# A change to a kernel

A Trainium2 kernel in raw Bass. Each change is traced through the code before it is run; then its result is given, and at the end why.

## The inputs

From the reference program:

~~~python
kernel_name = 'mk_sandwich_d1_jaxref_r8_95e8ee'
~~~

The reference program's inputs, by name, type and shape:

~~~text
L0_attn_hidden_size: float32 [4, 512, 512]
L0_attn_Wq_c: float32 [192, 512]
L0_attn_bq_c: float32 [192]
L0_attn_Wq_up: float32 [6144, 192]
L0_attn_bq_up: float32 [6144]
L0_attn_Wkv_c: float32 [128, 512]
L0_attn_bkv_c: float32 [128]
L0_attn_Wkv_up: float32 [8192, 64]
L0_attn_bkv_up: float32 [8192]
L0_attn_Wo: float32 [512, 128]
L0_attn_bo: float32 [512]
L0_ffn_w1: float32 [1376, 512]
L0_ffn_w2: float32 [1376, 512]
L0_ffn_w3: float32 [512, 1376]
~~~

## The kernel

This version passes the check below. Parts that the changes do not touch are left out, as marked.

~~~python
from contextlib import ExitStack
import numpy as np
import concourse.bass as bass
from concourse import mybir
F32 = mybir.dt.float32
F32R = mybir.dt.float32r
ALU = mybir.AluOpType
ACT = mybir.ActivationFunctionType
AX_X = mybir.AxisListType.X
P = 128
B, S, H = 4, 512, 512
TOK = B * S
NT = TOK // P
TB = S // P
HT = H // P
NH = 32
QL, C, ROPE, NOPE, VD = 192, 64, 64, 128, 128
PAIRS = NH // 2
NP = B * PAIRS
SCALE = 1.0 / float(np.sqrt(NOPE + ROPE))
EPS = 1e-5
# ... lines 22 to 29 left out
NCH = -(-(W3_AT + W3_Q * F) // CH)
QCOLS = NCH * CH
LEAD = NCH - NP
assert LEAD == 2
_NF4 = np.array([-1.0, -0.6961928009986877, -0.5250730514526367, -0.39491748809814453, -0.28444138169288635,
                 -0.18477343022823334, -0.09105003625154495, 0.0, 0.07958029955625534, 0.16093020141124725,
                 0.24611230194568634, 0.33791524171829224, 0.44070982933044434, 0.5626170039176941,
                 0.7229568362236023, 1.0], dtype=np.float32)
BOUNDS = [float(v) for v in (_NF4[:-1] + _NF4[1:]) * np.float32(0.5)]
STEPS = [float(v) for v in _NF4[1:] - _NF4[:-1]]
# ... lines 40 to 45 stand in the diff
    if not (isinstance(value, int) and value <= 0):
        engine.wait_ge(semaphore, value)
def layout(nc):
# ... lines 49 to 59 left out
    kept = put(shared, [
        ("m_all", [P, NH, 2, 2, P], F32R),
        ("q_bias", [P, NH], F32),
        ("kv_hi", [P, TOK], F32R), ("kv_lo", [P, TOK], F32R),
        ("qa_hi", [P, TOK], F32R), ("qa_lo", [P, TOK], F32R),
        ("qb", [P, TOK], F32R),
    ])
    quant = put(kept, [
        ("w_in", [P, 2, CH], F32), ("w_n", [P, CH], F32), ("below", [P, NEG, CH], F32), ("above", [P, 2, CH], F32),
        ("w_neg", [P, CH], F32), ("w_pos", [P, 2, CH], F32), ("w_out", [P, 2, CH], F32), ("w_max", [P, 2, CH // BLK], F32),
        ("w_safe", [P, CH // BLK], F32), ("w_rcp", [P, CH // BLK], F32), ("minus1", [P, CH], F32),
    ])
    put(quant, [
        ("prob", [P, 8, S], F32), ("prob_t", [P, 2, 2, TB, S], F32),
        ("qe_hi", [P, 2, S], F32R), ("qe_lo", [P, 2, S], F32R),
        ("m_now", [P, 2, 2, 2, 2, P], F32R), ("wv_now", [P, 2, VD], F32), ("c_now", [P, 2, TB, C], F32),
        ("bias_now", [P, 2, 2], F32), ("ctx", [P, 2, S], F32),
        ("inv_sum", [P, 2, S], F32),
# ... lines 78 to 92 stand in the diff
        ("w2_hi", [P, HT, FP], F32R), ("w2_lo", [P, HT, FP], F32R),
        ("w3_hi", [P, FT, H], F32R), ("w3_lo", [P, FT, H], F32R),
    ])
    put(x1t_at, [
        ("x1t_hi", [P, HT, S], F32R), ("x1t_lo", [P, HT, S], F32R),
        ("x1", [P, 2, TB, H], F32), ("xn", [P, TB, H], F32), ("tmp", [P, 2, H], F32),
        ("gate", [P, S], F32), ("hid", [P, S], F32),
        ("h_hi", [P, 2, S], F32R), ("h_lo", [P, 2, S], F32R),
        ("wo", [P, H], F32), ("bo", [P, H], F32), ("o_now", [P, S], F32),
        ("st2", [P, TB, 6], F32), ("mv2", [P, TB, 2], F32), ("sd2", [P, TB], F32), ("rs2", [P, TB], F32),
        ("st3", [P, TB, 6], F32), ("mv3", [P, TB, 2], F32), ("sd3", [P, TB], F32), ("rs3", [P, TB], F32),
# ... lines 104 to 112 stand in the diff
    with ExitStack() as ctx:
        m = layout(nc)
        banks = ctx.enter_context(nc.psum_tensor("banks", [P, 8, 512], F32))
        inv_row = nc.dram_tensor("inv_row", (2, 2, P, TB), F32, kind="Internal").ap()
        c_rows = nc.dram_tensor("c_rows", (P, B, TB, C), F32, kind="Internal").ap()
        dq = nc.dram_tensor("dq", (P, QCOLS), F32, kind="Internal").ap()
        def sem(name):
            return ctx.enter_context(nc.semaphore(name))
        def bank(k):
            return banks[:, k, :]
# ... lines 123 to 137 stand in the diff
        m_loaded, c_loaded, wv_loaded = (
            [sem(f"{n}{u}") for u in range(2)] for n in ("m_loaded", "c_loaded", "wv_loaded"))
        q_psum, q_hi, q_split = sem("q_psum"), sem("q_hi"), sem("q_split")
        score_psum, max_done, exp_done, rcp_done = (
            sem(n) for n in ("score_psum", "max_done", "exp_done", "rcp_done"))
        inv_stored, inv_loaded = ([sem(f"{n}{u}") for u in range(2)] for n in ("inv_stored", "inv_loaded"))
        probt_psum, probt_done = sem("probt_psum"), sem("probt_done")
        ctx_psum, ctx_done, o_psum, o_added = sem("ctx_psum"), sem("ctx_done"), sem("o_psum"), sem("o_added")
        dq_loaded = [sem(f"dq_loaded{u}") for u in range(2)]
        wt_psum, wt_hi, wt_split = sem("wt_psum"), sem("wt_hi"), sem("wt_split")
        ffn_consts, x1_in, o_now_done, y_psum, y_done, fenced = (
            sem(n) for n in ("ffn_consts", "x1_in", "o_now_done", "y_psum", "y_done", "fenced"))
        ln_a_stat, ln_a_var, ln_a_std, ln_a_inv, ln_a_norm, x1_done, xn_done = (
            sem(n) for n in ("ln_a_stat", "ln_a_var", "ln_a_std", "ln_a_inv", "ln_a_norm", "x1_done", "xn_done"))
        ln_b_stat, ln_b_var, ln_b_std, ln_b_inv = (sem(n) for n in ("ln_b_stat", "ln_b_var", "ln_b_std", "ln_b_inv"))
        x1t_psum, x1t_hi_done, x1t_split = sem("x1t_psum"), sem("x1t_hi_done"), sem("x1t_split")
        gate_psum, up_psum, silu_done, hid_done, h_hi_done, h_split = (
            sem(n) for n in ("gate_psum", "up_psum", "silu_done", "hid_done", "h_hi_done", "h_split"))
        down_psum, out_read, out_done, stored = sem("down_psum"), sem("out_read"), sem("out_done"), sem("stored")
# ... lines 157 to 192 stand in the diff
                g = n % PAIRS
                sp.dma_start(m["m_now"][:, u, :, :, :, :].bitcast(F32),
                             m["m_all"][:, bass.ds(2 * g, 2), :, :, :].bitcast(F32)).then_inc(m_loaded[u], 16)
                sp.dma_start(m["bias_now"][:, u, :], m["q_bias"][:, bass.ds(2 * g, 2)]).then_inc(m_loaded[u], 16)
            def load_c(n, u, first=False):
                if not first:
                    sp.wait_ge(ctx_psum, n - 1)
                sp.dma_start(m["c_now"][:, u, :, :], c_rows[:, bass.ds(n // PAIRS, 1), :, :]).then_inc(c_loaded[u], 16)
            def load_wv(n, u, first=False):
# ... lines 202 to 216 stand in the diff
            def store_inv(n, u):
                sp.wait_ge(rcp_done, n + 1)
                sp.dma_start(inv_row[u].rearrange("s p t -> p s t"),
                             m["rinv"][:, u, :].rearrange("p (s t) -> p s t", s=2)).then_inc(inv_stored[u], 16)
            def load_inv(n, u):
                sp.wait_ge(inv_stored[u], 8 * (n - u) + 16)
                for s in range(2):
                    sp.dma_start(m["inv_sum"][s * C:(s + 1) * C, u, :],
                                 inv_row[u, s].rearrange("p t -> (p t)").partition_broadcast(C)).then_inc(inv_loaded[u], 16)
# ... lines 226 to 254 left out
            def load_x1(b):
                sp.dma_start(m["x1"][:, b % 2, :, :], x_batch[:, b, :, :]).then_inc(x1_in, 16)
            def load_dq(i, u):
                after(sp, wt_psum, 3 * i - 3)
                for k, at in ((0, W1_AT), (1, W2_AT)):
                    sp.dma_start(m["dq_in"][:, u, k, :], dq[:, bass.ds(at + i * H, H)]).then_inc(dq_loaded[u], 16)
                for q in range(W3_Q):
                    sp.dma_start(m["dq_in"][:, u, 2, q * P:(q + 1) * P],
                                 dq[:, bass.ds(W3_AT + q * F + i * P, P)]).then_inc(dq_loaded[u], 16)
# ... lines 264 to 272 left out
            for b in range(B):
# ... lines 274 to 276 left out
                if b + 2 < B:
                    load_x1(b + 2)
        @blk.tensor
        def _(pe):
            def three(o, lhs, rhs, first=True, last=True):
# ... lines 282 to 298 stand in the diff
                    for k in range(HT):
# ... lines 300 to 330 stand in the diff
                    pe.wait_ge(m_loaded[u], 16 * (n - u) + 32)
                if not (isinstance(j, int) and j == 0):
                    pe.wait_ge(q_split, j)
                tok = bass.ds((n // PAIRS) * S, S)
                w = m["m_now"]
                pe.matmul(bank(6), w[:, u, s, 0, 0, :], m["qa_lo"][:, tok], start=True, stop=False)
                pe.matmul(bank(6), w[:, u, s, 0, 1, :], m["qa_hi"][:, tok], start=False, stop=False)
                pe.matmul(bank(6), w[:, u, s, 1, 1, :], m["qb"][:, tok], start=False, stop=False)
                pe.matmul(bank(6), w[:, u, s, 1, 0, :], m["qb"][:, tok], start=False, stop=False)
                pe.matmul(bank(6), w[:, u, s, 0, 0, :], m["qa_hi"][:, tok], start=False, stop=True).then_inc(q_psum, 1)
# ... lines 341 to 358 left out
            def values(n, u):
                pe.wait_ge(ctx_done, n + 1)
                pe.wait_ge(wv_loaded[u], 8 * (n - u) + 16)
                pe.matmul(bank(7), m["wv_now"][:, u, :], m["ctx"][:, u, :], start=True, stop=True).then_inc(o_psum, 1)
            def step(n, u, first=False, last=False):
                for tau in range(8):
# ... lines 365 to 370 left out
                    tok = bass.ds((n // PAIRS) * S, S)
                    three(bank(t), (m["qe_hi"][:, s, t * P:(t + 1) * P], m["qe_lo"][:, s, t * P:(t + 1) * P]),
                          (m["kv_hi"][:, tok], m["kv_lo"][:, tok])).then_inc(score_psum, 1)
                    if not (first and tau < 4):
                        transposes(k - 4, (tau + 4) % 8)
                    if tau == 0:
                        queries(n, 1, u)
                    if tau == 1 and not (isinstance(n, int) and n < 2):
                        attend(n - 2, u, TB - 1)
                    if tau == 3 and not (isinstance(n, int) and n < 2):
                        values(n - 2, u)
                    if tau == 4 and not last:
# ... lines 383 to 392 stand in the diff
                for u in range(2):
                    step(2 * i + u, u)
            step(NP - 2, 0)
# ... lines 396 to 473 left out
            with pe.Fori(1, B - 1) as b:
                batch(b)
            batch(B - 1, True)
        @blk.scalar
# ... lines 478 to 522 stand in the diff
                    act.wait_ge(score_psum, 4 * j - 4)
                split_hi(m["qe_hi"][:, s, :], bank(6), bias=m["bias_now"][:, u, s:s + 1]).then_inc(q_hi, 1)
            def evacuate(n, tau, u):
                act.wait_ge(probt_psum, 8 * n + tau + 1)
                if tau == 0 and not (isinstance(n, int) and n < 2):
                    act.wait_ge(ctx_psum, n - 1)
                s, t = tau // 4, tau % 4
                act.activation(m["prob_t"][:, u, s, :, t * P:(t + 1) * P],
                               bank(4 + tau % 2).rearrange("p (j q) -> p j q", j=TB), ACT.Copy).then_inc(probt_done, 1)
            def step(n, u, first=False, last=False):
                for tau in range(8):
# ... lines 534 to 537 left out
                    if tau == 0 and not (isinstance(n, int) and n < 2):
                        act.wait_ge(rcp_done, n - 1)
                    if not first:
                        act.wait_ge(probt_psum, k - 7)
                    act.activation(m["prob"][:, tau, :], bank(tau % 4), ACT.Exp, bias=m["negmax"][:, tau:tau + 1],
                                   accum_out=m["rowsum"][:, u, tau:tau + 1]).then_inc(exp_done, 1)
                    if tau == 1:
# ... lines 545 to 552 stand in the diff
            with act.Fori(1, NP // 2 - 1) as i:
                for u in range(2):
# ... lines 555 to 562 left out
            act.wait_ge(bvs_done, 1)
            def sum_of_heads(b):
                after(act, y_psum, TB * b)
                act.activation(m["o_now"][:, :], m["osum"][:, bass.ds(b * S, S)], ACT.Identity,
                               bias=m["bv_sum"][:, 0:1]).then_inc(o_now_done, 1)
            def deviation(which, b, n):
# ... lines 569 to 571 left out
                act.activation(sd[:, :], mv[:, :, 1], ACT.Sqrt, bias=m["eps2"][:, 0:1]).then_inc(std, 1)
            def turned_hi(b, t):
# ... lines 574 to 576 left out
                split_hi(m["x1t_hi"][:, :, t * P:(t + 1) * P],
                         bank(2 + t % 2).rearrange("p (k q) -> p k q", k=HT)).then_inc(x1t_hi_done, 1)
            def weights_hi(i):
                for w, hi in ((0, m["w1_hi"]), (1, m["w2_hi"])):
                    act.wait_ge(wt_psum, 3 * i + w + 1)
                    split_hi(hi[:, :, bass.ds(i * P, P)],
                             bank(4 + w).rearrange("p (k q) -> p k q", k=HT)).then_inc(wt_hi, 1)
# ... lines 584 to 593 left out
            def batch(b, first=False, last=False):
                for i in range(FT):
# ... lines 596 to 603 left out
                    split_hi(m["h_hi"][:, i % 2, :], m["hid"][:, :]).then_inc(h_hi_done, 1)
# ... lines 605 to 620 left out
        def _(pool):
            def blocks(ap):
                return ap.rearrange("p (k e) -> p k e", e=BLK)
            def chunk(n, u):
                for i in range(NEG):
# ... lines 626 to 629 left out
                    pool.tensor_tensor(m["w_neg"][:, :], m["below"][:, i, :],
                                       m["minus1"][:, :] if i == 0 else m["w_neg"][:, :], ALU.add).then_inc(pool_step, 1)
                pool.wait_ge(pos_done, n + 1)
                pool.wait_ge(pool_step, (NEG + 1) * n + NEG)
                pool.tensor_tensor(m["w_neg"][:, :], m["w_neg"][:, :], m["w_pos"][:, u, :], ALU.add).then_inc(pool_step, 1)
                pool.wait_ge(pool_step, (NEG + 1) * n + NEG + 1)
                if not (isinstance(n, int) and n < 2):
                    pool.wait_ge(chunk_out[u], 8 * (n - u))
# ... lines 638 to 644 stand in the diff
                for u in range(2):
                    chunk(2 * i + u, u)
        @blk.vector
        def _(dve):
            def f32(ap):
                return ap.bitcast(F32)
            def split_lo(o, full, hi):
                return dve.tensor_tensor(o, full, f32(hi), ALU.subtract)
# ... lines 653 to 659 left out
            def chunk_guard(n, u):
                dve.wait_ge(scaled, 4 * n + 1)
                dve.scalar_tensor_tensor(out=m["w_safe"][:, :], in0=m["w_max"][:, u, :], scalar=0.0, in1=m["w_max"][:, u, :],
                                         op0=ALU.is_equal, op1=ALU.add).then_inc(scaled, 1)
            def chunk_reciprocal(n):
                dve.wait_ge(scaled, 4 * n + 2)
                dve.reciprocal(m["w_rcp"][:, :], m["w_safe"][:, :]).then_inc(scaled, 1)
            def chunk_scale(n, u):
                dve.wait_ge(scaled, 4 * n + 3)
                after(dve, pos_done, n)
                dve.tensor_tensor(blocks(m["w_n"][:, :]), blocks(m["w_in"][:, u, :]),
                                  m["w_rcp"][:, :].unsqueeze(2).to_broadcast((P, CH // BLK, BLK)),
                                  ALU.mult).then_inc(scaled, 1)
            def level(n, u, i):
# ... lines 674 to 681 left out
                dve.tensor_scalar(to, m["w_n"][:, :], BOUNDS[NEG + i], STEPS[NEG + i],
                                  ALU.is_gt, ALU.mult).then_inc(above_done, 1)
                if i < NEG:
                    after(dve, pool_step, (NEG + 1) * (n - 1) + i + 1)
                    dve.tensor_scalar(m["below"][:, i, :], m["w_n"][:, :], BOUNDS[i], STEPS[i],
                                      ALU.is_gt, ALU.mult).then_inc(below_done, 1)
                if i >= 1:
# ... lines 689 to 758 stand in the diff
                                         in1=f32(m["qe_hi"][:, s, :]), op0=ALU.add, op1=ALU.subtract).then_inc(q_split, 1)
            def invert(n, u):
                dve.wait_ge(exp_done, 8 * n + 8)
                dve.reciprocal(m["rinv"][:, u, :], m["rowsum"][:, u, :]).then_inc(rcp_done, 1)
            def normalise(n, u):
                dve.wait_ge(ctx_psum, n + 1)
                dve.wait_ge(inv_loaded[u], 16 * (n - u) + 32)
                dve.tensor_tensor(m["ctx"][:, u, :].rearrange("p (t q) -> p t q", t=TB),
                                  bank(7).rearrange("p (t q) -> p t q", t=TB),
                                  m["inv_sum"][:, u, :].rearrange("p (q t) -> p t q", t=TB), ALU.mult).then_inc(ctx_done, 1)
            def add_output(n):
                dve.wait_ge(o_psum, n + 1)
                o = m["osum"][:, bass.ds((n // PAIRS) * S, S)]
                dve.tensor_tensor(o, bank(7), o, ALU.add).then_inc(o_added, 1)
            LEVELS_AT = {1: (0,), 3: (1, 2), 4: (3,), 5: (4, 5), 6: (6,), 7: (7,)}
            assert sum(map(len, LEVELS_AT.values())) == POS
            def step(n, u, first=False, last=False):
                c = n + LEAD
                for tau in range(8):
# ... lines 778 to 781 left out
                    dve.tensor_reduce(m["negmax"][:, tau:tau + 1], bank(tau % 4), AX_X, ALU.max, negate=True).then_inc(max_done, 1)
                    if tau == 0:
                        chunk_max(c, u)
                        chunk_guard(c, u)
                        if not first:
# ... lines 787 to 804 stand in the diff
            with dve.Fori(1, NP // 2 - 1) as i:
                for u in range(2):
# ... lines 807 to 809 left out
            invert(NP - 1, 1)
            normalise(NP - 2, 0)
# ... lines 812 to 818 stand in the diff
            def aggregate(st, mv, stat, var, count):
                dve.wait_ge(stat, count)
                dve.memset(m["fence2"][:, :], 0.0)
                for t in range(TB):
                    last = dve.bn_aggr(st_mv(mv, t), st_mv(st, t))
# ... lines 824 to 826 left out
            def attention_row(b, t):
# ... lines 828 to 830 left out
                dve.tensor_tensor(rows("xn", t), bank(2 + t % 2), m["bo"][:, :], ALU.add).then_inc(y_done, 1)
            def ln_y(b):
                dve.wait_ge(y_done, TB * b + TB)
                for t in range(TB):
                    dve.bn_stats(st_mv("st2", t), rows("xn", t)).then_inc(ln_a_stat, 1)
                aggregate("st2", "mv2", ln_a_stat, ln_a_var, 2 * TB * b + TB)
            def invert_std(which, count):
# ... lines 838 to 840 left out
                dve.reciprocal(m[rs][:, :], m[sd][:, :]).then_inc(inv, 1)
                dve.wait_ge(inv, count)
            def make_x1(b):
                invert_std("a", 2 * b + 1)
                for t in range(TB):
                    dve.tensor_scalar(rows("xn", t), rows("xn", t), m["mv2"][:, t, 0:1], m["rs2"][:, t:t + 1],
                                      ALU.subtract, ALU.mult).then_inc(ln_a_norm, 1)
                dve.wait_ge(x1_in, 16 * b + 16)
                x1 = m["x1"][:, bass.ds(b % 2, 1), :, :]
                for t in range(TB):
                    dve.wait_ge(ln_a_norm, TB * b + t + 1)
                    dve.tensor_tensor(x1[:, 0, t, :], x1[:, 0, t, :], rows("xn", t), ALU.add).then_inc(x1_done, 1)
                dve.wait_ge(x1_done, TB * b + TB)
                dve.memset(m["fence2"][:, :], 0.0)
                for t in range(TB):
                    dve.bn_stats(st_mv("st2", t), x1[:, 0, t, :]).then_inc(ln_a_stat, 1)
                aggregate("st2", "mv2", ln_a_stat, ln_a_var, 2 * TB * b + 2 * TB)
            def make_xn(b):
                invert_std("a", 2 * b + 2)
                x1 = m["x1"][:, bass.ds(b % 2, 1), :, :]
                for t in range(TB):
                    dve.tensor_scalar(rows("xn", t), x1[:, 0, t, :], m["mv2"][:, t, 0:1], m["rs2"][:, t:t + 1],
                                      ALU.subtract, ALU.mult).then_inc(xn_done, 1)
# ... lines 864 to 867 left out
            def weights_lo(i):
                for w, hi, lo in ((0, m["w1_hi"], m["w1_lo"]), (1, m["w2_hi"], m["w2_lo"])):
                    dve.wait_ge(wt_hi, 3 * i + w + 1)
                    split_lo(lo[:, :, bass.ds(i * P, P)], bank(4 + w).rearrange("p (k q) -> p k q", k=HT),
                             hi[:, :, bass.ds(i * P, P)]).then_inc(wt_split, 1)
# ... lines 873 to 933 left out
def kernel(L0_attn_hidden_size, L0_attn_Wq_c, L0_attn_bq_c, L0_attn_Wq_up, L0_attn_bq_up, L0_attn_Wkv_c,
# ... lines 935 to 943 left out
    bq_c = arr(L0_attn_bq_c)
# ... lines 945 to 960 left out
        "wq_cT": rows_to_tiles(wq_c),
        "bq_c": np.stack([bq_c[:P], np.concatenate([bq_c[P:], bq_c[P:]])], axis=1),
        "wkv_cT": rows_to_tiles(arr(L0_attn_Wkv_c).T),
# ... lines 964 to 986 left out
~~~

## The check

Each version is built for the chip and then run in the instruction-level simulator with its race detector on. The run must end, and the outputs must be finite and agree with the reference within bounds. A version can fail by a data race, a semaphore race, a deadlock, NaN or inf, wrong values, a read of memory that it has not written, or a refusal by the build. The simulator fills memory that was never written with NaN and refuses most reads of bytes that still belong to an earlier tile.

## Change 1, to the kernel above

~~~diff
--- before.py
+++ after.py
@@ -40,6 +40,7 @@
 LEVELS = len(BOUNDS)
 NEG = int(np.argmin(np.abs(_NF4)))
 POS = LEVELS - NEG
+HP = PAIRS // B
 PROJECT_AT, LN_AT, X1_AT, XN_AT = 2, 6, 7, 8
 SBUF_AT, SBUF_END = 16512, 229344
 def after(engine, semaphore, value):
@@ -78,15 +79,14 @@
         ("negmax", [P, 8], F32), ("rowsum", [P, 2, 8], F32), ("rinv", [P, 2, 8], F32),
     ])
     put(kept, [
-        ("c_nat", [P, B, TB, C], F32),
         ("x_all", [P, NT, H], F32), ("x_norm", [P, TB, H], F32),
-        ("xt_hi", [P, HT, S], F32R), ("xt_lo", [P, HT, S], F32R),
+        ("xt_hi", [P, HT, S], F32R), ("xt_lo", [P, HT, S], F32R), ("kv_f", [P, S], F32),
+        ("wn_in", [P, HP, 2, 2 * P], F32), ("wk_in", [P, HP, 2, C], F32), ("wr_in", [P, HP, 2, 2, ROPE], F32),
+        ("bqn", [P, NH], F32), ("bqr", [P, NH], F32), ("bv", [P, NH], F32), ("bqc", [P, 2], F32), ("bkvc", [P, 1], F32),
+        ("st1", [P, TB, 6], F32), ("mv1", [P, TB, 2], F32), ("sd1", [P, TB], F32), ("rs1", [P, TB], F32), ("eps1", [P, 1], F32), ("fence1", [P, 1], F32),
+        ("wkv_hi", [P, HT, P], F32R), ("wkv_lo", [P, HT, P], F32R),
         ("wq_hi", [P, HT, 2 * P], F32R), ("wq_lo", [P, HT, 2 * P], F32R),
-        ("wkv_hi", [P, HT, P], F32R), ("wkv_lo", [P, HT, P], F32R),
-        ("kv_f", [P, S], F32), ("bqc", [P, 2], F32), ("bkvc", [P, 1], F32),
-        ("bqn", [P, NH], F32), ("bqr", [P, NH], F32), ("bv", [P, NH], F32),
-        ("wn_in", [P, 2, 2, 2 * P], F32), ("wk_in", [P, 2, 2, C], F32), ("wr_in", [P, 2, 2, 2, ROPE], F32),
-        ("st1", [P, TB, 6], F32), ("mv1", [P, TB, 2], F32), ("sd1", [P, TB], F32), ("rs1", [P, TB], F32), ("eps1", [P, 1], F32), ("fence1", [P, 1], F32),
+        ("c_nat", [P, B, TB, C], F32), ("wkv", [P, HT, P], F32),
     ])
     x1t_at = put(shared, [
         ("w1_hi", [P, HT, FP], F32R), ("w1_lo", [P, HT, FP], F32R),
@@ -104,9 +104,7 @@
         ("eps2", [P, 1], F32), ("fence2", [P, 1], F32),
     ])
     m["dq_in"] = nc.alloc_sbuf_tensor_at("dq_in", [P, 2, 3, H], F32, offset=x1t_at)
-    raw = m["x_norm"][:, :, :].rearrange("p t d -> p (t d)")
-    m["wq"] = raw[:, 0:2 * HT * P].rearrange("p (k c) -> p k c", k=HT)
-    m["wkv"] = raw[:, 2 * HT * P:3 * HT * P].rearrange("p (k c) -> p k c", k=HT)
+    m["wq"] = m["x_all"][:, NT - TB:NT, :].rearrange("p t d -> p (t d)")[:, 0:2 * HT * P].rearrange("p (k c) -> p k c", k=HT)
     return m
 def block_kernel(nc, x, wq_cT, bq_c, wkv_cT, bkv_c, wq_nope, wq_ropeT, bq_nope, bq_rope, wk_up, wv_upT, bv_up,
                  woT, bo, w_ffn, ident, out):
@@ -123,15 +121,16 @@
         x_tiles = x.rearrange("(t p) d -> t p d", p=P)
         out_tiles = out.rearrange("(b t p) d -> p b t d", p=P, t=TB)
         x_batch = x.rearrange("(b t p) d -> p b t d", p=P, t=TB)
-        consts_in, weights_in, x_in = sem("consts_in"), sem("weights_in"), sem("x_in")
+        ident_in, consts_in, wkv_in, wq_in, x_in = (sem(n) for n in ("ident_in", "consts_in", "wkv_in", "wq_in", "x_in"))
+        x0_in = [sem(f"x0_in{t}") for t in range(TB)]
         wsplit_hi, wsplit = sem("wsplit_hi"), sem("wsplit")
         ln_stat, ln_var, ln_std, ln_rcp, ln_done = (sem(n) for n in ("ln_stat", "ln_var", "ln_std", "ln_rcp", "ln_done"))
         xt_psum, xt_hi_done, xt_split = sem("xt_psum"), sem("xt_hi_done"), sem("xt_split")
         proj_psum, proj_hi, proj_split = sem("proj_psum"), sem("proj_hi"), sem("proj_split")
         kvf_done, ct_psum, c_done, c_stored = (sem(n) for n in ("kvf_done", "ct_psum", "c_done", "c_stored"))
-        head_in = [sem(f"head_in{u}") for u in range(2)]
+        head_in = [sem(f"head_in{i}") for i in range(HP)]
         mh_psum, mh_hi, mh_split = sem("mh_psum"), sem("mh_hi"), sem("mh_split")
-        bvs_done, osum_zero, rope_bias = sem("bvs_done"), sem("osum_zero"), sem("rope_bias")
+        bvs_done, dve_consts, rope_bias = sem("bvs_done"), sem("dve_consts"), sem("rope_bias")
         chunk_in, chunk_out = ([sem(f"{n}{u}") for u in range(2)] for n in ("chunk_in", "chunk_out"))
         scaled, below_done, above_done, pos_done, pool_step, chunk_done = (
             sem(n) for n in ("scaled", "below_done", "above_done", "pos_done", "pool_step", "chunk_done"))
@@ -157,36 +156,34 @@
         blk = ctx.enter_context(nc.Block())
         @blk.sync
         def _(sp):
-            for a, b_ in ((m["ident"], ident), (m["bqc"], bq_c), (m["bkvc"], bkv_c), (m["bqn"], bq_nope),
-                          (m["bv"], bv_up)):
+            for t in range(TB):
+                sp.dma_start(m["x_all"][:, t, :], x_tiles[t]).then_inc(x0_in[t], 16)
+            sp.dma_start(m["ident"][:, :], ident).then_inc(ident_in, 16)
+            for a, b_ in ((m["bqc"], bq_c), (m["bkvc"], bkv_c), (m["bqn"], bq_nope), (m["bv"], bv_up)):
                 sp.dma_start(a[:, :], b_).then_inc(consts_in, 16)
             sp.dma_start(m["bqr"][C:P, :], bq_rope).then_inc(consts_in, 16)
-            for b in range(B):
-                if b >= 1:
-                    sp.wait_ge(x_in, 16 * TB * b)
-                for t in range(TB * b, TB * b + TB):
-                    sp.dma_start(m["x_all"][:, t, :], x_tiles[t]).then_inc(x_in, 16)
-                if b == 0:
-                    sp.dma_start(m["wq"][:, :, :], wq_cT).then_inc(weights_in, 16)
-                    sp.dma_start(m["wkv"][:, :, :], wkv_cT).then_inc(weights_in, 16)
+            def load_heads(b, i):
+                two = bass.ds(2 * (HP * b + i), 2)
+                sp.dma_start(m["wn_in"][:, i, :, :], wq_nope[:, two, :]).then_inc(head_in[i], 16)
+                sp.dma_start(m["wk_in"][:, i, :, :], wk_up[:, two, :]).then_inc(head_in[i], 16)
+                sp.dma_start(m["wr_in"][:, i, :, :, :], wq_ropeT[:, two, :, :]).then_inc(head_in[i], 16)
+            for i in range(HP):
+                load_heads(0, i)
+            for b in range(1, B):
+                if b == B - 1:
+                    sp.wait_ge(wsplit, 2)
+                if b >= 2:
+                    sp.wait_ge(x_in, 16 * (b - 1))
+                sp.dma_start(m["x_all"][:, TB * b:TB * (b + 1), :], x_batch[:, b, :, :]).then_inc(x_in, 16)
+            with sp.Fori(1, B) as b:
+                for i in range(HP):
+                    sp.wait_ge(mh_split, HP * b - HP + i + 1)
+                    load_heads(b, i)
             def load_chunk(n, u):
                 sp.dma_start(m["w_in"][:, u, :], w_ffn[:, bass.ds(n * CH, CH)]).then_inc(chunk_in[u], 16)
             def store_chunk(n, u):
                 sp.wait_ge(chunk_done, n + 1)
                 sp.dma_start(dq[:, bass.ds(n * CH, CH)], m["w_out"][:, u, :]).then_inc(chunk_out[u], 16)
-            def load_heads(p, u):
-                sp.dma_start(m["wn_in"][:, u, :, :], wq_nope[:, bass.ds(2 * p, 2), :]).then_inc(head_in[u], 16)
-                sp.dma_start(m["wk_in"][:, u, :, :], wk_up[:, bass.ds(2 * p, 2), :]).then_inc(head_in[u], 16)
-                sp.dma_start(m["wr_in"][:, u, :, :, :], wq_ropeT[:, bass.ds(2 * p, 2), :, :]).then_inc(head_in[u], 16)
-            for u in range(2):
-                load_heads(u, u)
-            def part(i):
-                for u in range(2):
-                    after(sp, mh_split, 2 * i + u + 1)
-                    load_heads(2 * i + 2 + u, u)
-            part(0)
-            with sp.Fori(1, PAIRS // 2 - 1) as i:
-                part(i)
             def load_m(n, u, first=False):
                 if not first:
                     sp.wait_ge(q_split, 2 * n - 2)
@@ -202,15 +199,15 @@
                 if not first:
                     sp.wait_ge(o_psum, n - 1)
                 sp.dma_start(m["wv_now"][:, u, :], wv_upT[:, bass.ds((n % PAIRS) * VD, VD)]).then_inc(wv_loaded[u], 16)
+            sp.wait_ge(ln_done, NT)
+            for n in range(2):
+                load_chunk(n, n)
             sp.wait_ge(mh_split, PAIRS)
             sp.wait_ge(rope_bias, 1)
+            load_m(0, 0, True)
             sp.wait_ge(c_done, B)
             sp.dma_start(c_rows, m["c_nat"][:, :, :, :]).then_inc(c_stored, 16)
             sp.wait_ge(c_stored, 16)
-            sp.wait_ge(osum_zero, 3)
-            for n in range(2):
-                load_chunk(n, n)
-            load_m(0, 0, True)
             for n in range(LEAD):
                 store_chunk(n, n % 2)
                 load_chunk(n + 2, n % 2)
@@ -282,17 +279,27 @@
                 pe.matmul(o, lhs[0], rhs[1], start=first, stop=False)
                 pe.matmul(o, lhs[1], rhs[0], start=False, stop=False)
                 return pe.matmul(o, lhs[0], rhs[0], start=False, stop=last)
-            pe.wait_ge(consts_in, 96)
-            pe.wait_ge(wsplit, 2)
-            def part(b):
-                for t in range(TB):
-                    after(pe, ln_done, TB * b + t + 1)
-                    after(pe, xt_split, TB * b + max(0, t - 1))
-                    for k in range(HT):
-                        last = pe.transpose(bank(t % 2)[:, k * P:(k + 1) * P],
-                                            m["x_norm"][:, t, k * P:(k + 1) * P], m["ident"][:, :])
-                    last.then_inc(xt_psum, 1)
-                after(pe, xt_split, TB * b + TB)
+            def turn_x(b, t):
+                pe.wait_ge(ln_done, TB * b + t + 1)
+                after(pe, xt_split, TB * b + t - 1)
+                for k in range(HT):
+                    last = pe.transpose(bank(t % 2)[:, k * P:(k + 1) * P],
+                                        m["x_norm"][:, t, k * P:(k + 1) * P], m["ident"][:, :])
+                last.then_inc(xt_psum, 1)
+            def make_m(b, i):
+                p, u = HP * b + i, i % 2
+                pe.wait_ge(head_in[i], 48 * b + 48)
+                after(pe, mh_split, p - 1)
+                for h in range(2):
+                    for ab in range(2):
+                        pe.matmul(bank(6 + u)[:, (2 * h + ab) * C:(2 * h + ab + 1) * C],
+                                  m["wn_in"][:, i, h, ab * P:(ab + 1) * P], m["wk_in"][:, i, h, :],
+                                  start=True, stop=True)
+                    last = pe.matmul(bank(6 + u)[0:C, 4 * C + h:4 * C + h + 1], m["wk_in"][:, i, h, :],
+                                     m["bqn"][:, bass.ds(2 * p + h, 1)], start=True, stop=True)
+                last.then_inc(mh_psum, 1)
+            def project_x(b):
+                pe.wait_ge(xt_split, TB * b + TB)
                 after(pe, proj_split, 3 * b)
                 blocks = [(m["wkv_hi"], m["wkv_lo"], 0), (m["wq_hi"], m["wq_lo"], 0), (m["wq_hi"], m["wq_lo"], P)]
                 for j, (hi, lo, at) in enumerate(blocks):
@@ -300,31 +307,30 @@
                         last = three(bank(2 + j), (hi[:, k, at:at + P], lo[:, k, at:at + P]),
                                      (m["xt_hi"][:, k, :], m["xt_lo"][:, k, :]), k == 0, k == HT - 1)
                     last.then_inc(proj_psum, 1)
-                after(pe, kvf_done, b + 1)
+            def turn_c(b):
+                pe.wait_ge(kvf_done, b + 1)
                 after(pe, c_done, b)
                 for t in range(TB):
                     last = pe.transpose(bank(5)[:, t * P:(t + 1) * P], m["kv_f"][:, t * P:(t + 1) * P],
                                         m["ident"][:, :])
                 last.then_inc(ct_psum, 1)
-            part(0)
-            with pe.Fori(1, B) as b:
-                part(b)
-            def part(i):
-                for u in range(2):
-                    p = 2 * i + u
-                    after(pe, head_in[u], 48 * i + 48)
-                    after(pe, mh_split, 2 * i)
-                    for h in range(2):
-                        for ab in range(2):
-                            pe.matmul(bank(6 + u)[:, (2 * h + ab) * C:(2 * h + ab + 1) * C],
-                                      m["wn_in"][:, u, h, ab * P:(ab + 1) * P], m["wk_in"][:, u, h, :],
-                                      start=True, stop=True)
-                        last = pe.matmul(bank(6 + u)[0:C, 4 * C + h:4 * C + h + 1], m["wk_in"][:, u, h, :],
-                                         m["bqn"][:, bass.ds(2 * p + h, 1)], start=True, stop=True)
-                    last.then_inc(mh_psum, 1)
-            part(0)
-            with pe.Fori(1, PAIRS // 2) as i:
-                part(i)
+            def prelude(b, first=False, last=False):
+                turn_x(b, 0)
+                turn_x(b, 1)
+                if first:
+                    pe.wait_ge(consts_in, 80)
+                make_m(b, 0)
+                turn_x(b, 2)
+                make_m(b, 1)
+                turn_x(b, 3)
+                make_m(b, 2)
+                make_m(b, 3)
+                if first:
+                    pe.wait_ge(wsplit, 2)
+                project_x(b)
+                if last:
+                    queries(0, 0, 0)
+                turn_c(b)
             def queries(n, s, u):
                 j = 2 * n + s
                 if s == 0:
@@ -383,10 +389,13 @@
                         queries(n + 1, 0, 1 - u)
                     if tau >= 5 and not first:
                         attend(n - 1, 1 - u, tau - 5)
+            pe.wait_ge(ident_in, 16)
+            prelude(0, first=True)
+            with pe.Fori(1, B - 1) as b:
+                prelude(b)
+            prelude(B - 1, last=True)
             pe.wait_ge(proj_split, 3 * B)
             pe.wait_ge(c_done, B)
-            pe.wait_ge(mh_split, PAIRS)
-            queries(0, 0, 0)
             step(0, 0, first=True)
             step(1, 1)
             with pe.Fori(1, NP // 2 - 1) as i:
@@ -478,45 +487,60 @@
         def _(act):
             def split_hi(o, i, **kw):
                 return act.activation(o, i, ACT.Identity if "bias" in kw else ACT.Copy, **kw)
-            act.wait_ge(weights_in, 32)
-            split_hi(m["wkv_hi"][:, :, :], m["wkv"][:, :, :]).then_inc(wsplit_hi, 1)
-            split_hi(m["wq_hi"][:, :, :], m["wq"][:, :, :]).then_inc(wsplit_hi, 1)
-            act.wait_ge(consts_in, 96)
-            def part(b):
-                after(act, ln_var, TB * b + TB)
+            act.dma_start(m["wkv"][:, :, :], wkv_cT).then_inc(wkv_in, 16)
+            act.dma_start(m["wq"][:, :, :], wq_cT).then_inc(wq_in, 16)
+            def deviation_x(b):
+                act.wait_ge(ln_var, b + 1)
                 act.activation(m["sd1"][:, :], m["mv1"][:, :, 1], ACT.Sqrt, bias=m["eps1"][:, 0:1]).then_inc(ln_std, 1)
-                after(act, proj_psum, 3 * b)
-                for t in range(TB):
-                    after(act, xt_psum, TB * b + t + 1)
-                    split_hi(m["xt_hi"][:, :, t * P:(t + 1) * P],
-                             bank(t % 2).rearrange("p (k q) -> p k q", k=HT)).then_inc(xt_hi_done, 1)
+            def turned_x_hi(b, t):
+                act.wait_ge(xt_psum, TB * b + t + 1)
+                if t == 0:
+                    after(act, proj_psum, 3 * b)
+                split_hi(m["xt_hi"][:, :, t * P:(t + 1) * P],
+                         bank(t % 2).rearrange("p (k q) -> p k q", k=HT)).then_inc(xt_hi_done, 1)
+            def m_hi(b, i):
+                p, u = HP * b + i, i % 2
+                act.wait_ge(mh_psum, p + 1)
+                dst = m["m_all"][:, bass.ds(2 * p, 2), :, :, :].rearrange("p h a k c -> p (h a) k c")
+                act.activation(dst[:, :, 0, 0:C], bank(6 + u)[:, 0:4 * C].rearrange("p (a c) -> p a c", a=4),
+                               ACT.Copy, scale=SCALE).then_inc(mh_hi, 1)
+                act.activation(dst[:, :, 0, C:P], m["wr_in"][:, i, :, :, :].rearrange("p h a c -> p (h a) c"),
+                               ACT.Copy, scale=SCALE).then_inc(mh_hi, 1)
+                act.activation(m["q_bias"][0:C, bass.ds(2 * p, 2)], bank(6 + u)[0:C, 4 * C:4 * C + 2],
+                               ACT.Copy, scale=SCALE).then_inc(mh_hi, 1)
+            def projections_hi(b):
                 tok = bass.ds(b * S, S)
                 for j, (hi, bias) in enumerate(((m["kv_hi"], m["bkvc"][:, 0:1]), (m["qa_hi"], m["bqc"][:, 0:1]),
                                                 (m["qb"], m["bqc"][:, 1:2]))):
-                    after(act, proj_psum, 3 * b + j + 1)
+                    act.wait_ge(proj_psum, 3 * b + j + 1)
                     split_hi(hi[:, tok], bank(2 + j), bias=bias).then_inc(proj_hi, 1)
-                after(act, ct_psum, b + 1)
+                act.wait_ge(ct_psum, b + 1)
                 act.activation(m["c_nat"][:, bass.ds(b, 1), :, :],
                                bank(5).rearrange("p (a t q) -> p a t q", a=1, t=TB)[:, :, :, 0:C],
                                ACT.Copy).then_inc(c_done, 1)
-            part(0)
-            with act.Fori(1, B) as b:
-                part(b)
-            def part(i):
-                for u in range(2):
-                    p = 2 * i + u
-                    after(act, mh_psum, p + 1)
-                    dst = m["m_all"][:, bass.ds(2 * p, 2), :, :, :].rearrange("p h a k c -> p (h a) k c")
-                    act.activation(dst[:, :, 0, 0:C], bank(6 + u)[:, 0:4 * C].rearrange("p (a c) -> p a c", a=4),
-                                   ACT.Copy, scale=SCALE).then_inc(mh_hi, 1)
-                    act.activation(dst[:, :, 0, C:P], m["wr_in"][:, u, :, :, :].rearrange("p h a c -> p (h a) c"),
-                                   ACT.Copy, scale=SCALE).then_inc(mh_hi, 1)
-                    act.activation(m["q_bias"][0:C, bass.ds(2 * p, 2)], bank(6 + u)[0:C, 4 * C:4 * C + 2],
-                                   ACT.Copy, scale=SCALE).then_inc(mh_hi, 1)
-            part(0)
-            with act.Fori(1, PAIRS // 2) as i:
-                part(i)
+            def prelude(b, last=False):
+                turned_x_hi(b, 0)
+                turned_x_hi(b, 1)
+                m_hi(b, 0)
+                turned_x_hi(b, 2)
+                m_hi(b, 1)
+                turned_x_hi(b, 3)
+                m_hi(b, 2)
+                m_hi(b, 3)
+                if not last:
+                    deviation_x(b + 1)
+                projections_hi(b)
+            act.wait_ge(wkv_in, 16)
+            split_hi(m["wkv_hi"][:, :, :], m["wkv"][:, :, :]).then_inc(wsplit_hi, 1)
+            act.wait_ge(dve_consts, 1)
+            deviation_x(0)
+            act.wait_ge(wq_in, 16)
+            split_hi(m["wq_hi"][:, :, :], m["wq"][:, :, :]).then_inc(wsplit_hi, 1)
+            act.wait_ge(consts_in, 80)
             act.activation(m["q_bias"][C:P, :], m["bqr"][C:P, :], ACT.Copy, scale=SCALE).then_inc(rope_bias, 1)
+            with act.Fori(0, B - 1) as b:
+                prelude(b)
+            prelude(B - 1, last=True)
             def queries_hi(j, s, u):
                 act.wait_ge(q_psum, j + 1)
                 if not (isinstance(j, int) and j < 2):
@@ -545,8 +569,6 @@
                         queries_hi(2 * n + 1, 1, u)
                     if tau == 5 and not last:
                         queries_hi(2 * n + 2, 0, 1 - u)
-            act.wait_ge(mh_split, PAIRS)
-            act.wait_ge(proj_split, 3 * B)
             queries_hi(0, 0, 0)
             step(0, 0, first=True)
             step(1, 1)
@@ -638,7 +660,7 @@
                 pool.tensor_tensor(blocks(m["w_out"][:, u, :]), blocks(m["w_neg"][:, :]),
                                    m["w_max"][:, u, :].unsqueeze(2).to_broadcast((P, CH // BLK, BLK)),
                                    ALU.mult).then_inc(chunk_done, 1)
-            pool.wait_ge(osum_zero, 3)
+            pool.wait_ge(dve_consts, 3)
             for n in range(2):
                 chunk(n, n)
             with pool.Fori(1, NCH // 2) as i:
@@ -689,70 +711,98 @@
                     dve.wait_ge(above_done, (2 * POS - 2) * n + 2 * i)
                     dve.tensor_tensor(m["w_pos"][:, u, :], m["w_pos"][:, u, :], m["above"][:, i % 2, :],
                                       ALU.add).then_inc(above_done if i < POS - 1 else pos_done, 1)
-            dve.memset(m["eps1"][:, :], EPS).then_inc(osum_zero, 1)
-            dve.memset(m["osum"][:, :], 0.0).then_inc(osum_zero, 1)
-            dve.wait_ge(consts_in, 96)
-            dve.tensor_reduce(m["bv_sum"][:, :], m["bv"][:, :], AX_X, ALU.add).then_inc(bvs_done, 1)
-            for k, (f, hi, lo) in enumerate((("wkv", "wkv_hi", "wkv_lo"), ("wq", "wq_hi", "wq_lo"))):
-                dve.wait_ge(wsplit_hi, k + 1)
+            dve.memset(m["eps1"][:, :], EPS).then_inc(dve_consts, 1)
+            def means(b, first=False):
+                if not first:
+                    dve.wait_ge(x_in, 16 * b)
+                    dve.memset(m["fence1"][:, :], 0.0)
+                for t in range(TB):
+                    if first:
+                        dve.wait_ge(x0_in[t], 16)
+                    dve.bn_stats(m["st1"][:, t, :], x_tile(b, t)).then_inc(ln_stat, 1)
+                dve.wait_ge(ln_stat, TB * b + TB)
+                dve.memset(m["fence1"][:, :], 0.0)
+                for t in range(TB):
+                    last = dve.bn_aggr(m["mv1"][:, t, :], m["st1"][:, t, :])
+                last.then_inc(ln_var, 1)
+            def x_tile(b, t):
+                return m["x_all"][:, bass.ds(TB * b + t, 1), :].rearrange("p a d -> p (a d)")
+            def normalise_x(b):
+                dve.wait_ge(ln_std, b + 1)
+                dve.reciprocal(m["rs1"][:, :], m["sd1"][:, :]).then_inc(ln_rcp, 1)
+                dve.wait_ge(ln_rcp, b + 1)
+                after(dve, xt_psum, TB * b)
+                for t in range(TB):
+                    dve.tensor_scalar(m["x_norm"][:, t, :], x_tile(b, t), m["mv1"][:, t, 0:1], m["rs1"][:, t:t + 1],
+                                      ALU.subtract, ALU.mult).then_inc(ln_done, 1)
+            def weights_split(k, f, hi, lo):
+                dve.wait_ge(wsplit_hi, k)
                 split_lo(m[lo][:, :, :], m[f][:, :, :], m[hi][:, :, :]).then_inc(wsplit, 1)
-            dve.wait_ge(wsplit, 2)
-            def part(b):
-                after(dve, x_in, 16 * TB * b + 16 * TB)
-                after(dve, ln_done, TB * b)
-                for t in range(TB):
-                    dve.bn_stats(m["st1"][:, t, :], m["x_all"][:, bass.ds(TB * b + t, 1), :].rearrange("p a d -> p (a d)")).then_inc(ln_stat, 1)
-                after(dve, ln_stat, TB * b + TB)
-                dve.memset(m["fence1"][:, :], 0.0)
-                for t in range(TB):
-                    dve.bn_aggr(m["mv1"][:, t, :], m["st1"][:, t, :]).then_inc(ln_var, 1)
-                after(dve, ln_std, b + 1)
-                dve.reciprocal(m["rs1"][:, :], m["sd1"][:, :]).then_inc(ln_rcp, 1)
-                after(dve, ln_rcp, b + 1)
-                after(dve, xt_psum, TB * b)
-                for t in range(TB):
-                    dve.tensor_scalar(m["x_norm"][:, t, :], m["x_all"][:, bass.ds(TB * b + t, 1), :].rearrange("p a d -> p (a d)"),
-                                      m["mv1"][:, t, 0:1], m["rs1"][:, t:t + 1], ALU.subtract, ALU.mult).then_inc(ln_done, 1)
-                for t in range(TB):
-                    after(dve, xt_hi_done, TB * b + t + 1)
-                    split_lo(m["xt_lo"][:, :, t * P:(t + 1) * P], bank(t % 2).rearrange("p (k q) -> p k q", k=HT),
-                             m["xt_hi"][:, :, t * P:(t + 1) * P]).then_inc(xt_split, 1)
-                tok = bass.ds(b * S, S)
-                after(dve, proj_hi, 3 * b + 1)
+            def turned_x_lo(b, t):
+                dve.wait_ge(xt_hi_done, TB * b + t + 1)
+                split_lo(m["xt_lo"][:, :, t * P:(t + 1) * P], bank(t % 2).rearrange("p (k q) -> p k q", k=HT),
+                         m["xt_hi"][:, :, t * P:(t + 1) * P]).then_inc(xt_split, 1)
+            def m_lo(b, i):
+                p, u = HP * b + i, i % 2
+                dve.wait_ge(mh_hi, 3 * p + 3)
+                dst = m["m_all"][:, bass.ds(2 * p, 2), :, :, :].rearrange("p h a k c -> p (h a) k c")
+                dve.scalar_tensor_tensor(out=dst[:, :, 1, C:P], in0=m["wr_in"][:, i, :, :, :].rearrange("p h a c -> p (h a) c"),
+                                         scalar=SCALE, in1=f32(dst[:, :, 0, C:P]), op0=ALU.mult, op1=ALU.subtract)
+                dve.scalar_tensor_tensor(out=dst[:, :, 1, 0:C], in0=bank(6 + u)[:, 0:4 * C].rearrange("p (a c) -> p a c", a=4),
+                                         scalar=SCALE, in1=f32(dst[:, :, 0, 0:C]), op0=ALU.mult,
+                                         op1=ALU.subtract).then_inc(mh_split, 1)
+            def kv_full(b):
+                dve.wait_ge(proj_hi, 3 * b + 1)
                 after(dve, ct_psum, b)
                 dve.tensor_scalar(m["kv_f"][:, :], bank(2), m["bkvc"][:, 0:1], None, ALU.add).then_inc(kvf_done, 1)
-                for j, (lo, hi, bias, r) in enumerate(((m["kv_lo"], m["kv_hi"], m["bkvc"][:, 0:1], 0),
-                                                       (m["qa_lo"], m["qa_hi"], m["bqc"][:, 0:1], 0),
-                                                       (m["qb"], m["qb"], m["bqc"][:, 1:2], C))):
-                    after(dve, proj_hi, 3 * b + j + 1)
-                    dve.scalar_tensor_tensor(out=lo[r:P, tok], in0=bank(2 + j)[r:P, :], scalar=bias[r:P, :],
-                                             in1=f32(hi[r:P, tok]), op0=ALU.add, op1=ALU.subtract).then_inc(proj_split, 1)
-            part(0)
-            with dve.Fori(1, B) as b:
-                part(b)
-            def part(i):
-                for u in range(2):
-                    p = 2 * i + u
-                    after(dve, mh_hi, 3 * p + 3)
-                    dst = m["m_all"][:, bass.ds(2 * p, 2), :, :, :].rearrange("p h a k c -> p (h a) k c")
-                    dve.scalar_tensor_tensor(out=dst[:, :, 1, C:P], in0=m["wr_in"][:, u, :, :, :].rearrange("p h a c -> p (h a) c"),
-                                             scalar=SCALE, in1=f32(dst[:, :, 0, C:P]), op0=ALU.mult, op1=ALU.subtract)
-                    dve.scalar_tensor_tensor(out=dst[:, :, 1, 0:C], in0=bank(6 + u)[:, 0:4 * C].rearrange("p (a c) -> p a c", a=4),
-                                             scalar=SCALE, in1=f32(dst[:, :, 0, 0:C]), op0=ALU.mult,
-                                             op1=ALU.subtract).then_inc(mh_split, 1)
-            part(0)
-            with dve.Fori(1, PAIRS // 2) as i:
-                part(i)
-            dve.wait_ge(mh_split, PAIRS)
-            dve.wait_ge(c_stored, 16)
-            dve.memset(m["minus1"][:, :], float(_NF4[0])).then_inc(osum_zero, 1)
-            for n in range(LEAD):
+            def projection_lo(b, j):
+                lo, hi, bias, r = ((m["kv_lo"], m["kv_hi"], m["bkvc"][:, 0:1], 0),
+                                   (m["qa_lo"], m["qa_hi"], m["bqc"][:, 0:1], 0),
+                                   (m["qb"], m["qb"], m["bqc"][:, 1:2], C))[j]
+                dve.wait_ge(proj_hi, 3 * b + j + 1)
+                tok = bass.ds(b * S, S)
+                dve.scalar_tensor_tensor(out=lo[r:P, tok], in0=bank(2 + j)[r:P, :], scalar=bias[r:P, :],
+                                         in1=f32(hi[r:P, tok]), op0=ALU.add, op1=ALU.subtract).then_inc(proj_split, 1)
+            def lead_chunk(n):
                 chunk_max(n, n)
                 chunk_guard(n, n)
                 chunk_reciprocal(n)
                 chunk_scale(n, n)
                 for i in range(POS):
                     level(n, n, i)
+            def prelude(b, first=False, last=False):
+                turned_x_lo(b, 0)
+                turned_x_lo(b, 1)
+                m_lo(b, 0)
+                turned_x_lo(b, 2)
+                m_lo(b, 1)
+                turned_x_lo(b, 3)
+                if first:
+                    weights_split(2, "wq", "wq_hi", "wq_lo")
+                m_lo(b, 2)
+                m_lo(b, 3)
+                if last:
+                    dve.memset(m["minus1"][:, :], float(_NF4[0])).then_inc(dve_consts, 1)
+                    lead_chunk(0)
+                else:
+                    means(b + 1)
+                    normalise_x(b + 1)
+                kv_full(b)
+                projection_lo(b, 0)
+                if last:
+                    lead_chunk(1)
+                projection_lo(b, 1)
+                projection_lo(b, 2)
+            means(0, first=True)
+            weights_split(1, "wkv", "wkv_hi", "wkv_lo")
+            normalise_x(0)
+            dve.memset(m["osum"][:, :], 0.0).then_inc(dve_consts, 1)
+            dve.wait_ge(consts_in, 80)
+            dve.tensor_reduce(m["bv_sum"][:, :], m["bv"][:, :], AX_X, ALU.add).then_inc(bvs_done, 1)
+            prelude(0, first=True)
+            with dve.Fori(1, B - 1) as b:
+                prelude(b)
+            prelude(B - 1, last=True)
             def queries_lo(j, s, u):
                 dve.wait_ge(q_hi, j + 1)
                 dve.scalar_tensor_tensor(out=m["qe_lo"][:, s, :], in0=bank(6), scalar=m["bias_now"][:, u, s:s + 1],
@@ -787,18 +837,16 @@
                             invert(n - 1, 1 - u)
                     if tau == 1:
                         chunk_scale(c, u)
+                        if not (isinstance(n, int) and n < 2):
+                            normalise(n - 2, u)
                     if tau == 2:
                         queries_lo(2 * n + 1, 1, u)
-                        if not (isinstance(n, int) and n < 2):
-                            normalise(n - 2, u)
                     if tau == 4 and not (isinstance(n, int) and n < 2):
                         add_output(n - 2)
                     if tau == 6 and not last:
                         queries_lo(2 * n + 2, 0, 1 - u)
                     for i in LEVELS_AT.get(tau, ()):
                         level(c, u, i)
-            dve.wait_ge(rope_bias, 1)
-            dve.wait_ge(osum_zero, 3)
             queries_lo(0, 0, 0)
             step(0, 0, first=True)
             step(1, 1)
@@ -812,7 +860,7 @@
             add_output(NP - 2)
             normalise(NP - 1, 1)
             add_output(NP - 1)
-            dve.memset(m["eps2"][:, :], EPS).then_inc(osum_zero, 1)
+            dve.memset(m["eps2"][:, :], EPS).then_inc(dve_consts, 1)
             dve.wait_ge(ffn_consts, 32)
             def rows(name, t):
                 return m[name][:, t, :]
~~~

### Trace

1. The diff in order.
   - `HP = PAIRS // B` = 16 // 4 = 4.
   - Prelude layout: `c_nat`, `wkv_hi/lo`, `wq_hi/lo` move to the end, head inputs get 4 slots, `wkv` gets its own bytes, and `wq` aliases the `x_all` tail.
   - Semaphores: `ident_in`, `wkv_in`, `wq_in`, `x0_in[t]`, four `head_in`, `dve_consts`.
   - SP: new input order, and `load_chunk` and `load_m(0, 0, True)` issued earlier.
   - PE: `turn_x`, `make_m`, `project_x`, `turn_c` interleaved, with `queries(0, 0, 0)` inside the last prelude.
   - ACT: weight DMAs and an interleaved prelude.
   - Pool: wait renamed.
   - DVE: interleaved prelude with the lead chunks inside it; `normalise` moves from tau 2 to tau 1; late waits removed.

2. Does the aliased `wq` meet the x load? `wq` takes 1024 floats of tiles 12 and 13. The b = 3 load is preceded by `sp.wait_ge(wsplit, 2)`. The second `weights_split` increments it after its own read, and it waited `wsplit_hi` 2, which ACT gives after reading `wq`. The alias closes. x loads for b = 2 and 3 wait `x_in` 16 and 32, so each DVE value `16 * b` names one completed DMA.

3. Head inputs: slot i is reloaded for b after `mh_split >= HP*b - HP + i + 1`. For b = 1, i = 0 that is 1, given by `m_lo(0,0)`. For b = 3, i = 3 it is 12, from p = 11. DVE waited `mh_hi` 3p+3 first, so ACT and PE are finished with the slot. PE waits 48b+48, exactly three DMAs. No reuse before a read.

4. Banks 6 and 7: `make_m` uses 6+u after `mh_split >= p-1`, which releases the previous user of that bank. Banks 0/1 follow `xt_split`, 2..4 `proj_split`, and 5 `c_done`. `queries(0,0,0)` writes bank 6 in the last prelude; its `m_loaded` wait follows SP's `mh_split` 16, so bank 6 is free.

5. Early chunks: do they overwrite x data? CH is on a left-out line. NCH = NP+2 = 66. A width of 256 is what lets the attention list fit beside 65536 bytes of `m_all` and 40960 of kv/qa/qb, under the limit of 229344 - 16512 = 212832. The quant list is then w_in 2048, w_n 1024, below 7168, above 2048, w_neg 1024, w_pos 2048, w_out 2048, minus1 1024, and about 64 of small tiles (BLK is not printed): about 18496. That covers tiles 0..9 of `x_all`. The chunk load waits `ln_done` 16, and the DVE chunk work follows `normalise_x(3)`. Batch 3 sits at 24576..32768, clear of this. The early chunks hold.

6. What lies under the early `load_m(0, 0, True)`? Offsets from `kept`, attention list: prob 18496..34880, prob_t to 67648, qe_hi to 71744, qe_lo to 75840, m_now to 84032, wv_now to 85056, c_now to 87104, then bias_now for 16 bytes. Slot 0 of `m_now` is 75840..79936.

7. The new prelude list from the same base: x_all to 32768, x_norm to 40960, xt_hi to 49152, xt_lo to 57344, kv_f to 59392, wn_in to 67584, wk_in to 69632, wr_in to 73728, and small tiles to about 74292. Then wkv_hi to 76340, wkv_lo to 78388, wq_hi to 82484, wq_lo to 86580, c_nat to 90676, wkv to 92724. Rounding each tile's start could shift this by a few hundred bytes. Slot 0 of `m_now` therefore covers all or nearly all of `wkv_lo`, and parts of `wkv_hi` and `wq_hi`. A different CH would need about 16 KiB more quant space to clear it, and that space does not exist.

8. Is the last read of those weights ordered before the load? SP waits `ln_done` 16, `mh_split` 16 and `rope_bias` 1, then issues `load_m(0, 0, True)`; `c_done` B is waited only afterwards. `mh_split` 16 comes from `m_lo(3,3)`, whose chain is `mh_psum` 16, then `mh_hi` 48. On PE, `make_m(3,3)` gives `mh_psum` 16, and only after that does `project_x(3)` run 36 matmuls reading `wkv_hi`, `wkv_lo`, `wq_hi` and `wq_lo`. No increment by those matmuls (`proj_psum` 10..12) stands in front of the load. The DMA writes `m_now[:, 0]` while PE may be reading the same bytes, and nothing orders them. `rope_bias` is given on ACT before its first prelude and orders nothing here. The old code had `c_done` B ahead of `load_m`, which implied that the last projection was finished.

9. Second overlap: `bias_now[:, 0]` at about 87104 falls within batch 0 of `c_nat` (86580..87604). The bias DMA is issued before `sp.dma_start(c_rows, m["c_nat"]...)`. So the `c_rows` source bytes can carry bias values.

10. Remaining places. The `dve_consts` wait for 3 counts eps1, osum and minus1, all issued by DVE in order; eps2 makes 4 much later. ACT's wait for 1 names eps1. `normalise` at tau 1 waits `ctx_psum` and `inv_loaded` as before. PE reaches attend(n-2, u, TB-1) at tau 1 before it can need the result, so no cycle shows. The head of `step(0,0)` on PE keeps `proj_split` 12 and `c_done` 4. `qe_hi` at 67648 overlays wk_in/wr_in only after `mh_split` 16, by way of `m_loaded` and `q_psum`.

11. Weighing: no deadlock or space refusal appears. Space is about 115328 + 95472 = 210800 of 212832 if the unseen shared list is near 8.7 KiB, and the attention list did not grow. The unordered pair of step 8 exists on every schedule and precedes any output comparison; step 9 is a second fault. Wrong projections could follow, but the race detector should speak first. The forecast is a data race between the `m_now` load and the weight reads of `project_x(3)`. The remaining doubt is the unprinted CH and `put`.

Verdict before the run: it fails with a data race (chance of passing: 9 in 100).

### Result

The version failed with a data race.

~~~text
RaceCondition: Single-core race (core 0)
WRITE(m_now_74) without proper synchronization with prior op READ(wkv_lo_103) which is PE instruction #282, but this WRITE is only synchronized with PE instructions through #280. The current op is SDMA packets on HWDGE queue of SP (qSPDynamicHW) engines 0,1,2,3,4,5,6,7,8,9,10,11,12,13,14,15 (#63 on engine 0).
Prior Instruction I-919 :  PE Matmult out=[dt.float32@banks_set+1024:[[4096, 128], [1, 512]]] in=[dt.float32r@xt_hi_85_set:[[2048, 128], [1, 512]], dt.float32r@wkv_lo_103_set:[[512, 128], [1, 128]]] start_tensor_calc=False stop_tensor_calc=False tile_size=(128, 128) tile_position=(0, 0) 
Current Instruction I-266 :  SP DMACopy wait:S[rope_bias]>=1 out=[dt.float32@m_now_74_set:[[2048, 128], [1, 1024]]] in=[dt.float32@m_all_52_set:[[16384, 128], [1, 1024]]] queue=qSPDynamicHW mode=Copy oob_is_err=True cce_op=AluOpType.bypass single_packet=False ant_dge_precooked=False  update:S[m_loaded0]+=16
~~~

## Trying a fix

Steps 6 to 9 found this fault. Step 8 is the message: `m_now_74` waits only for `rope_bias` and the earlier SP waits, which cover PE through #280, while `wkv_lo_103` is read by #282. A repair that keeps the early load and adds no wait must put only dead bytes under slot 0 of `m_now` and, for step 9, under `bias_now`.

~~~diff
--- before.py
+++ after.py
@@ -82,10 +82,10 @@
         ("x_all", [P, NT, H], F32), ("x_norm", [P, TB, H], F32),
         ("xt_hi", [P, HT, S], F32R), ("xt_lo", [P, HT, S], F32R), ("kv_f", [P, S], F32),
-        ("wn_in", [P, HP, 2, 2 * P], F32), ("wk_in", [P, HP, 2, C], F32), ("wr_in", [P, HP, 2, 2, ROPE], F32),
         ("bqn", [P, NH], F32), ("bqr", [P, NH], F32), ("bv", [P, NH], F32), ("bqc", [P, 2], F32), ("bkvc", [P, 1], F32),
         ("st1", [P, TB, 6], F32), ("mv1", [P, TB, 2], F32), ("sd1", [P, TB], F32), ("rs1", [P, TB], F32), ("eps1", [P, 1], F32), ("fence1", [P, 1], F32),
         ("wkv_hi", [P, HT, P], F32R), ("wkv_lo", [P, HT, P], F32R),
         ("wq_hi", [P, HT, 2 * P], F32R), ("wq_lo", [P, HT, 2 * P], F32R),
-        ("c_nat", [P, B, TB, C], F32), ("wkv", [P, HT, P], F32),
+        ("wn_in", [P, HP, 2, 2 * P], F32), ("wk_in", [P, HP, 2, C], F32), ("wr_in", [P, HP, 2, 2, ROPE], F32),
+        ("wkv", [P, HT, P], F32), ("c_nat", [P, B, TB, C], F32),
     ])
     x1t_at = put(shared, [
~~~

With a likely CH of 256, `wn_in` covers about 72244..80436 and holds slot 0 of `m_now`; `wkv` covers about 86580..88628 and holds `bias_now`. Both are dead by `mh_split` 16 and `wsplit` 2. `c_nat` falls under `ctx` and `inv_sum`, used after `c_stored`. The split weights now lie under `prob_t`, `qe_hi` and `qe_lo`, written after the last `proj_psum`. The total is unchanged, and no wait is added. The unprinted CH, the rounding in `put` and a hidden second race remain. Chance of passing: 83 in 100.

The patched version passed the check.

The run confirms that the moved tiles clear the reported race, and no second race or wrong value showed; the patched version was not run on a chip. The patch cures the fault: no wait is added, the early load stays, and no part of the change is given up. The offsets rest on an unprinted CH and `put`, as the forecast says. The move of `c_nat` was not tested alone. No other printed place needs mending.

## Why change 1 failed

Rule: a DMA may write bytes only when the waits or drains ahead of it imply the last read by a compute engine of every tile that held them, and a head-product count implies no matmul issued after those products. The simulator's race detector demands that chain. In the passing kernel all the projections preceded the head products, and `c_done` B also stood before the load. A chip could be harmed too: the code lets the DMA overwrite weights that pending matmuls still read.

The trace in hindsight. Step 8 decided it, resting on the overlap in step 7. One number in step 7 is false: "a different CH would need about 16 KiB more quant space to clear it"; by the trace's own offsets, moving slot 0 from 75840 past the end of `wq_lo` at 86580 takes 10740 bytes, which is still more than the 2032 bytes that step 11 leaves, on its guess for the unseen shared list. Steps 5 to 7 rest on a guessed CH and BLK and an unseen `put`; the message confirms the overlap with `wkv_lo`, not the exact offsets. The second fault, in step 9, is sound by the code on those offsets, but no run showed it. The patched version lacks it, since `bias_now` then lies over `wkv`, whose last read `wsplit` 2 covers.

To carry over. When a load is issued earlier and the phases it waited for are interleaved, list every tile under its destination and check that the remaining waits imply each tile's last read, on the queue order of the reading engine.
